# DLRM tower: embedding lookups, pairwise bilinear interactions, three-layer MLP

A Trainium2 kernel in raw Bass, and a series of changes to it. Each change is traced through the code, then its result is given.

The kernel takes 2048 rows in five blocks and fills `x_T`, the transposed embeddings of forty fields, by two routes: `turn` transposes rows gathered by GpSimd, and `look` multiplies one-hot tiles from `one_hot` with tables split into three bf16 terms. Each of 229 cycles handles one or two chunk pairs: `project` writes `U` on TensorE, `multiply` forms `prod` on VectorE, and `sum_up` adds it into `bank_z`, which ScalarE copies to `z` in `keep_z`. Most look and MLP parts are spread over the cycles by `MISC_AT`; these share the bank `misc`, which `keep_look` and `keep_mlp` empty. Each engine runs its own fixed program, and semaphores such as `multiplied`, `misc_kept`, `turn_kept`, `z_kept` and `ones_used` order the reuse of every slot.

## The inputs

The reference program's inputs, by name, type and shape:

~~~text
dense_ctx: float32 [2048, 16]
ids: int32 [2048, 40]
tbl_0: float32 [1000, 32]
tbl_1: float32 [12500, 32]
tbl_2: float32 [1250, 32]
tbl_3: float32 [1250, 32]
tbl_4: float32 [12500, 32]
tbl_5: float32 [125000, 32]
tbl_6: float32 [125000, 32]
tbl_7: float32 [125000, 32]
tbl_8: float32 [12500, 32]
tbl_9: float32 [1250, 32]
tbl_10: float32 [1000, 32]
tbl_11: float32 [12500, 32]
tbl_12: float32 [12500, 32]
tbl_13: float32 [12500, 32]
tbl_14: float32 [125000, 32]
tbl_15: float32 [125000, 32]
tbl_16: float32 [1250, 32]
tbl_17: float32 [125000, 32]
tbl_18: float32 [12500, 32]
tbl_19: float32 [12500, 32]
tbl_20: float32 [12500, 32]
tbl_21: float32 [12500, 32]
tbl_22: float32 [1250, 32]
tbl_23: float32 [1250, 32]
tbl_24: float32 [1000, 32]
tbl_25: float32 [12500, 32]
tbl_26: float32 [12500, 32]
tbl_27: float32 [1250, 32]
tbl_28: float32 [1250, 32]
tbl_29: float32 [12500, 32]
tbl_30: float32 [1000, 32]
tbl_31: float32 [12500, 32]
tbl_32: float32 [12500, 32]
tbl_33: float32 [12500, 32]
tbl_34: float32 [1000, 32]
tbl_35: float32 [12500, 32]
tbl_36: float32 [1250, 32]
tbl_37: float32 [1250, 32]
tbl_38: float32 [1000, 32]
tbl_39: float32 [1000, 32]
W_top1: float32 [796, 512]
b_top1: float32 [512]
W_top2: float32 [512, 256]
b_top2: float32 [256]
W_top3: float32 [256, 1]
L0_rec_bilinear_matrices: float32 [780, 32, 32]
~~~

## The kernel

This version passes the check below.

~~~python
import numpy as np
import concourse.bass as bass
import concourse.mybir as mybir
from contextlib import ExitStack
F32 = mybir.dt.float32
F16 = mybir.dt.float16
BF16 = mybir.dt.bfloat16
I32 = mybir.dt.int32
ALU = mybir.AluOpType
ACT = mybir.ActivationFunctionType
P = 128
FIELDS, DIM = 40, 32
BATCH, DENSE = 2048, 16
H1, H2 = 512, 256
CF = P // DIM
CHUNKS = FIELDS // CF
PAIRS = FIELDS * (FIELDS - 1) // 2
ROWS = [256, 512, 512, 512, 256]
OFF = [sum(ROWS[:o]) for o in range(len(ROWS))]
BLOCKS = len(ROWS)
NB = max(ROWS)
SUBS = NB // P
assert sum(ROWS) == BATCH
CHUNK_OF_STEP = [CHUNKS - 1 - c for c in range(CHUNKS)]
UNITS = [(a, J) for a in CHUNK_OF_STEP for J in range(CHUNKS - 1, a - 1, -1)]
NU = len(UNITS)
FIRST_UNIT = [UNITS.index((a, CHUNKS - 1)) for a in CHUNK_OF_STEP]
UPT = 8
ZT = (NU + UPT - 1) // UPT
DENSE_SLOT = UPT - 1
assert NU % UPT == UPT - 1 and DENSE == CF * CF
def slot_runs():
    runs = []
    for t in range(ZT):
        ks = range(t * UPT, min(NU, (t + 1) * UPT))
        for a in CHUNK_OF_STEP:
            js = [UNITS[k][1] for k in ks if UNITS[k][0] == a]
            if js:
                first = min(k for k in ks if UNITS[k][0] == a) - t * UPT
                runs.append((t, a, min(js), max(js), first))
    return runs
RUNS = slot_runs()
SLOT = {(a, J): slot + J - lo for _, a, lo, hi, slot in RUNS for J in range(lo, hi + 1)}
def rows_of(k):
    a, J = UNITS[k]
    return range(CF - 1) if a == J else range(CF)
def half_rows(ks, h):
    return [r for r in range(2 * h, 2 * h + 2) if any(r in rows_of(k) for k in ks)]
CYCLES, FIRST_CYCLE = [], []
for _o in range(BLOCKS):
    _k = 0
    FIRST_CYCLE.append(len(CYCLES))
    while _k < NU:
        _ks = [_k]
        while (len(_ks) * ROWS[_o] < NB and _ks[-1] + 1 < NU and (_ks[-1] + 1) % UPT
               and UNITS[_ks[-1] + 1][0] == UNITS[_k][0]):
            _ks.append(_ks[-1] + 1)
        CYCLES.append((_o, _ks))
        _k += len(_ks)
G = len(CYCLES)
FIRST_CYCLE.append(G)
CYCLE_OF = {(o, k): g for g, (o, ks) in enumerate(CYCLES) for k in ks}
def pair(i, j):
    return i * (FIELDS - 1) - i * (i - 1) // 2 + (j - i - 1)
W_WIDTH = [P * (CHUNKS - a) for a in CHUNK_OF_STEP]
W_START = [sum(W_WIDTH[:c]) for c in range(CHUNKS)]
W_COLS = sum(W_WIDTH)
W1_LOADS = []
for _t, _a, _lo, _hi, _slot in RUNS:
    for _i in range(CF * _a, CF * _a + CF):
        _j = max(CF * _lo, _i + 1)
        if _j < CF * _hi + CF:
            W1_LOADS.append((_t, DIM * (_i - CF * _a) + CF * _slot + _j - CF * _lo, pair(_i, _j), CF * _hi + CF - _j))
for _r in range(CF):
    W1_LOADS.append((ZT - 1, DIM * _r + CF * DENSE_SLOT, PAIRS + CF * _r, CF))
MLP_LOADS = len(W1_LOADS) + 4
KC, KP = 10, 125
GROUPS = [[36, 37, 38, 39], [0, 9, 2, 3], [28, 30, 34, 27], [16, 24, 22, 23]]
LOOKED = [f for fs in GROUPS for f in fs]
VOCAB = {0: 1000, 24: 1000, 30: 1000, 34: 1000, 38: 1000, 39: 1000, 2: 1250, 3: 1250, 9: 1250, 16: 1250,
         22: 1250, 23: 1250, 27: 1250, 28: 1250, 36: 1250, 37: 1250}
LOOKS = [[2, 3, 1]] + [[0, 2, 3, 1] if o <= 1 else [0, 1] for o in range(1, BLOCKS)]
LOOKED_IN = [[f for q in LOOKS[o] for f in GROUPS[q]] for o in range(BLOCKS)]
GATHERED = [[[f for f in range(CF) if CF * a + f not in LOOKED_IN[o]] for a in CHUNK_OF_STEP] for o in range(BLOCKS)]
REACH = [4, 1, 2, 1]
def runs(places):
    found = []
    for p in places:
        if found and p == found[-1][1] + 1 and p - found[-1][0] < REACH[found[-1][0]]:
            found[-1][1] = p
        else:
            found.append([p, p])
    return found
def looked_runs(q):
    found = []
    for s, field in enumerate(GROUPS[q]):
        J, f = divmod(field, CF)
        if (found and found[-1][0] == J and found[-1][1] + found[-1][3] == f
                and found[-1][3] < min(REACH[found[-1][1]], REACH[found[-1][2]])):
            found[-1][3] += 1
        else:
            found.append([J, f, s, 1])
    return found
MLP_DEPTH = [ZT] * (H1 // P) + [H1 // P] * (H2 // P) + [H2 // P]
RESULTS = len(MLP_DEPTH)
JOBS = [("look", 0, q) for q in LOOKS[0][:2]]
MISC_AT = {g: [] for g in range(-1, G)}
def place(job, parts, first, cycles):
    JOBS.append(job)
    for i in range(parts):
        MISC_AT[first + i * cycles // parts].append(job + (i,))
def shares(o):
    if o:
        wide = 3 in LOOKS[o]
        found = [(("mlp", o - 1, j), ZT, 5 if wide else 6) for j in range(H1 // P)]
        found[2:2] = [(("look", o, 1), KC, 6)]
        found = [(("look", o, 3), KC, 4)][:wide] + found
        found += [(("mlp", o - 1, j), MLP_DEPTH[j], w) for j, w in ((4, 3), (5, 3), (6, 1))]
    else:
        found = [(None, 0, 10), (("look", o, 1), KC, 9), (None, 0, 15)]
    return found + ([(("look", o + 1, q), KC, 8) for q in (0, 2) if q in LOOKS[o + 1]] if o + 1 < BLOCKS else [])
for _o in range(BLOCKS):
    _at, _n = 0, FIRST_CYCLE[_o + 1] - FIRST_CYCLE[_o] - 1
    for _job, _parts, _share in shares(_o):
        _cycles = max(3 if _job[0] == "look" else 1, _share * _n // (NU - 2)) if _job else _share * _n // (NU - 2)
        if _job:
            place(_job, _parts, FIRST_CYCLE[_o] + _at, _cycles)
        _at += _cycles
    assert _at <= _n
for _j in range(RESULTS):
    JOBS.append(("mlp", BLOCKS - 1, _j))
JOB = {job: n for n, job in enumerate(JOBS)}
JOB_PARTS = {job: KC if job[0] == "look" else MLP_DEPTH[job[2]] for job in JOBS}
LOOK_ORDER = [job[1:] for job in JOBS if job[0] == "look"]
LOOK_PART = {(o, q, k): n * KC + k for n, (o, q) in enumerate(LOOK_ORDER) for k in range(KC)}
TURN_AT = {g: [] for g in range(-2, G)}
for _o in range(BLOCKS):
    for _c in range(CHUNKS):
        if GATHERED[_o][_c]:
            TURN_AT[max(-2, CYCLE_OF[(_o, FIRST_UNIT[_c])] - (3 if _o else 2))].append((_o, _c))
TURNS = [t for g in range(-2, G) for t in TURN_AT[g]]
TURN = {t: n for n, t in enumerate(TURNS)}
U_SLOTS = 3
U_USERS = [("turn",) + t for t in TURN_AT[-2]]
for _g in range(-1, G):
    if _g + 1 < G:
        U_USERS += [("half", _g + 1, 0), ("half", _g + 1, 1)]
    U_USERS += [("turn",) + t for t in TURN_AT[_g]]
U_USE = {user: n for n, user in enumerate(U_USERS)}
X_SLOTS, R_SLOTS, P_SLOTS, Z_SLOTS, ONES = 13, 6, 6, 10, 4
def x_slot(o, J):
    return (o * CHUNKS + CHUNK_OF_STEP.index(J)) % X_SLOTS
def turned_with(slot, n):
    return sum((ROWS[o] // P) * len(GATHERED[o][c]) for o, c in TURNS[:n + 1] if TURN[(o, c)] % R_SLOTS == slot)
def dlrm_tower(nc, dense_ctx, ids, tables, W_top1, b_top1, W_top2, b_top2, W_top3, bil, out):
    with ExitStack() as ctx:
        def sb(name, shape, dt=F32):
            return ctx.enter_context(nc.sbuf_tensor(name, shape, dt))
        def ps(name, shape):
            return ctx.enter_context(nc.psum_tensor(name, shape, F32))
        def sem(name):
            return ctx.enter_context(nc.semaphore(name))
        NL = len(LOOKED)
        idx = sb("idx", [P, BATCH // P, FIELDS], I32)
        idx_f = sb("idx_f", [P, BATCH // P, NL])
        idx_T = sb("idx_T", [NL, BATCH], F16)
        idx_wide = sb("idx_wide", [KP, 2, CF, NB], F16)
        row_of = sb("row_of", [P, KC])
        row_of_i = sb("row_of_i", [P, KC], I32)
        tabs = sb("tabs", [P, NL, 3, KC * DIM], BF16)
        ones = sb("ones", [KP, ONES, CF, NB], BF16)
        rows = sb("rows", [P, R_SLOTS, SUBS, CF, DIM])
        x_T = sb("x_T", [P, X_SLOTS, NB])
        W = sb("W", [P, W_COLS])
        prod = sb("prod", [P, P_SLOTS, 2, NB])
        z = sb("z", [P, Z_SLOTS, NB])
        W1 = sb("W1", [P, ZT, H1])
        W2 = sb("W2", [P, H1 // P, H2])
        W3 = sb("W3", [P, H2 // P])
        b1 = sb("b1", [P, H1 // P])
        b2 = sb("b2", [P, H2 // P])
        h1 = sb("h1", [P, H1 // P, NB])
        h2 = sb("h2", [P, H2 // P, NB])
        y = sb("y", [1, NB])
        whole = [z[:, ZT:], h1[:], prod[:, 0:P_SLOTS // 2], prod[:, P_SLOTS // 2:]]
        flat = [whole[0].rearrange("p s n -> p (s n)"), whole[1].rearrange("p s n -> p (s n)"),
                whole[2].rearrange("p s r n -> p (s r n)"), whole[3].rearrange("p s r n -> p (s r n)")]
        stage = [part[:, 0:CF * KC * DIM].rearrange("p (f n) -> p f n", f=CF) for part in flat]
        dense = sb("dense", [P, SUBS, CF, DIM])
        ident = sb("ident", [P, P])
        select = sb("select", [P, 2 * DIM - CF])
        idx_rows = nc.dram_tensor("idx_rows", (NL, BATCH), F16).ap()
        U = ps("U", [P, 2 * U_SLOTS, NB])
        bank_z = ps("bank_z", [P, NB])
        misc = ps("misc", [P, NB])
        ids_loaded = sem("ids_loaded")
        W_zeroed, stage_zeroed, W1_zeroed = sem("W_zeroed"), sem("stage_zeroed"), sem("W1_zeroed")
        dense_zeroed, select_zeroed, constants = sem("dense_zeroed"), sem("select_zeroed"), sem("constants")
        ident_made, row_of_made = sem("ident_made"), sem("row_of_made")
        tabs_landed = [sem(f"tabs_landed{q}") for q in range(len(GROUPS))]
        hi_split, rest_made, mid_split, low_split = sem("hi_split"), sem("rest_made"), sem("mid_split"), sem("low_split")
        idx_f_made, idx_T_full, idx_T_made = sem("idx_f_made"), sem("idx_T_full"), sem("idx_T_made")
        first_stored, idx_stored = sem("first_stored"), sem("idx_stored")
        wide_landed = [sem(f"wide_landed{s}") for s in range(2)]
        row_of_f_made = sem("row_of_f_made")
        ones_made, ones_used = sem("ones_made"), sem("ones_used")
        gathered = [sem(f"gathered{s}") for s in range(R_SLOTS)]
        turned, turn_kept = sem("turned"), sem("turn_kept")
        W_landed = [sem(f"W_landed{c}") for c in range(CHUNKS)]
        mlp_loaded = sem("mlp_loaded")
        U_made, multiplied, summed = sem("U_made"), sem("multiplied"), sem("summed")
        z_kept = sem("z_kept")
        mlp_full, misc_kept = sem("mlp_full"), sem("misc_kept")
        y_stored = sem("y_stored")
        dense_loaded = sem("dense_loaded")
        block = ctx.enter_context(nc.Block())
        def group_cols(q):
            return slice(CF * q, CF * q + CF)
        split_order = LOOKS[0] + [0]
        def look_bank(o, q):
            return bank_z if (o, q) == (0, LOOKS[0][1]) else misc
        def last_use(n):
            o, c = divmod(n, CHUNKS)
            return 2 * (CYCLE_OF[(o, UNITS.index((0, CHUNK_OF_STEP[c])))] + 1)
        @block.sync
        def _(sp):
            sp.dma_start(idx[:], ids.rearrange("(t p) f -> p t f", p=P)).then_inc(ids_loaded, 16)
            def load_W(c):
                for r in range(CF):
                    i = CF * CHUNK_OF_STEP[c] + r
                    if i < FIELDS - 1:
                        sp.dma_start(W[r * DIM:(r + 1) * DIM, W_START[c] + (r + 1) * DIM:W_START[c] + W_WIDTH[c]
                                       ].rearrange("d (j e) -> d j e", e=DIM),
                                     bil[pair(i, i + 1):pair(i, FIELDS - 1) + 1].rearrange("j d e -> d j e")
                                     ).then_inc(W_landed[c], 16)
            def load_tabs(q):
                for s, f in enumerate(GROUPS[q]):
                    sp.dma_start(stage[q][0:VOCAB[f] // KC, s, :],
                                 tables[f].rearrange("(p k) d -> p (k d)", k=KC)).then_inc(tabs_landed[q], 16)
            def load_wide(n):
                o, q = LOOK_ORDER[n]
                if n >= 2:
                    sp.wait_ge(ones_made, (n - 1) * KC)
                if o == 1:
                    sp.wait_ge(idx_stored, 16)
                sp.dma_start(idx_wide[:, n % 2, :, 0:ROWS[o]],
                             idx_rows[group_cols(q), OFF[o]:OFF[o] + ROWS[o]].partition_broadcast(KP)
                             ).then_inc(wide_landed[n % 2], 16)
            def load_dense(o):
                if o:
                    sp.wait_ge(summed, FIRST_CYCLE[o])
                for t in range(ROWS[o] // P):
                    sp.dma_start(dense[:, t, :, CF * DENSE_SLOT:],
                                 dense_ctx[OFF[o] + t * P:OFF[o] + t * P + P, :].rearrange("p (r s) -> p r s", s=CF)
                                 ).then_inc(dense_loaded, 16)
            def store_y(o):
                sp.wait_ge(misc_kept, JOB[("mlp", o, RESULTS - 1)] + 1)
                sp.dma_start(out[OFF[o]:OFF[o] + ROWS[o], :].rearrange("n o -> o n"), y[0:1, 0:ROWS[o]]
                             ).then_inc(y_stored, 16)
            sp.wait_ge(stage_zeroed, 1)
            load_tabs(2)
            load_tabs(3)
            sp.wait_ge(W_zeroed, 1)
            load_W(0)
            sp.wait_ge(idx_T_made, 1)
            sp.dma_start(idx_rows[:, 0:ROWS[0]], idx_T[:, 0:ROWS[0]]).then_inc(first_stored, 16)
            load_W(1)
            sp.wait_ge(first_stored, 16)
            load_wide(0)
            load_wide(1)
            load_W(2)
            load_W(3)
            sp.wait_ge(idx_T_made, 2)
            sp.dma_start(idx_rows[:, ROWS[0]:], idx_T[:, ROWS[0]:]).then_inc(idx_stored, 16)
            load_W(4)
            load_wide(2)
            load_wide(3)
            sp.wait_ge(stage_zeroed, 2)
            load_tabs(1)
            load_W(5)
            load_tabs(0)
            for c in range(6, CHUNKS):
                load_W(c)
            sp.wait_ge(dense_zeroed, 1)
            load_dense(0)
            sp.wait_ge(W1_zeroed, 1)
            for t, row, at, n in W1_LOADS:
                sp.dma_start(W1[row:row + n, t, :], W_top1[at:at + n, :]).then_inc(mlp_loaded, 16)
            sp.dma_start(W2[:], W_top2.rearrange("(m p) n -> p m n", p=P)).then_inc(mlp_loaded, 16)
            with nc.allow_non_contiguous_dma(reason="biases and output column, a few values"):
                sp.dma_start(W3[:], W_top3.rearrange("(m p) o -> p (m o)", p=P)).then_inc(mlp_loaded, 16)
                sp.dma_start(b1[:], b_top1.rearrange("(m p) -> p m", p=P)).then_inc(mlp_loaded, 16)
                sp.dma_start(b2[:], b_top2.rearrange("(m p) -> p m", p=P)).then_inc(mlp_loaded, 16)
            for n in range(4, LOOK_ORDER.index((1, 1)) + 1):
                load_wide(n)
            for o in range(1, BLOCKS):
                load_dense(o)
                loads = [n for n, (b, _) in enumerate(LOOK_ORDER) if b == o + 1]
                for n in loads[:2]:
                    load_wide(n)
                store_y(o - 1)
                for n in loads[2:]:
                    load_wide(n)
            store_y(BLOCKS - 1)
            sp.wait_ge(y_stored, 16 * BLOCKS)
        @block.gpsimd
        def _(pool):
            nc.gpsimd.memset(ident[:], 0.0).then_inc(ident_made, 1)
            nc.gpsimd.iota(row_of_i[:], pattern=[[1, KC]], base=0, channel_multiplier=KC).then_inc(row_of_made, 1)
            pool.wait_ge(ident_made, 1)
            nc.gpsimd.affine_select(out=ident[:], in_=ident[:], compare_op=ALU.not_equal, fill=1.0, base=0,
                                    pattern=[[-1, P]], channel_multiplier=1).then_inc(ident_made, 1)
            pool.wait_ge(ids_loaded, 16)
            for n, (o, c) in enumerate(TURNS):
                if n >= R_SLOTS:
                    pool.wait_ge(turned, n - R_SLOTS + 1)
                for f in GATHERED[o][c]:
                    field = CF * CHUNK_OF_STEP[c] + f
                    for t in range(ROWS[o] // P):
                        nc.gpsimd.indirect_dma_start(
                            out=rows[:, n % R_SLOTS, t, f, :], out_offset=None, in_=tables[field][:, :],
                            in_offset=bass.IndirectOffsetOnAxis(
                                ap=idx[:, OFF[o] // P + t, field:field + 1], axis=0),
                        ).then_inc(gathered[n % R_SLOTS], 16)
        @block.scalar
        def _(act):
            def split_hi(q):
                act.wait_ge(tabs_landed[q], 16 * CF)
                nc.scalar.activation(tabs[0:KP, group_cols(q), 0, :], stage[q][0:KP], ACT.Copy).then_inc(hi_split, 1)
            def split_mid(q):
                act.wait_ge(rest_made, split_order.index(q) + 1)
                nc.scalar.activation(tabs[0:KP, group_cols(q), 1, :], stage[q][0:KP], ACT.Copy).then_inc(mid_split, 1)
            def keep_z(o, t):
                act.wait_ge(summed, CYCLE_OF[(o, min(NU, t * UPT + UPT) - 1)] + 1)
                at = o * ZT + t
                if at >= Z_SLOTS:
                    before = (at - Z_SLOTS) // ZT
                    act.wait_ge(mlp_full, before * RESULTS + H1 // P)
                nc.scalar.activation(z[:, at % Z_SLOTS, 0:ROWS[o]], bank_z[:, 0:ROWS[o]], ACT.Copy
                                     ).then_inc(z_kept, 1)
            def keep_turn(o, c):
                n, N = TURN[(o, c)], ROWS[o]
                at = 2 * (U_USE[("turn", o, c)] % U_SLOTS)
                if o * CHUNKS + c >= X_SLOTS:
                    act.wait_ge(multiplied, last_use(o * CHUNKS + c - X_SLOTS))
                act.wait_ge(turned, n + 1)
                for first, end in runs(GATHERED[o][c]):
                    lo, hi = DIM * first, DIM * end + DIM
                    last = nc.scalar.activation(x_T[lo:hi, x_slot(o, CHUNK_OF_STEP[c]), 0:N], U[lo:hi, at, 0:N],
                                                ACT.Copy)
                last.then_inc(turn_kept, 1)
            def keep_look(o, q):
                N, bank = ROWS[o], look_bank(o, q)
                act.wait_ge(ones_used, LOOK_PART[(o, q, KC - 1)] + 1)
                for J, f, s, count in looked_runs(q):
                    n = o * CHUNKS + CHUNK_OF_STEP.index(J)
                    if n >= X_SLOTS:
                        act.wait_ge(multiplied, last_use(n - X_SLOTS))
                    last = nc.scalar.activation(x_T[f * DIM:(f + count) * DIM, x_slot(o, J), 0:N],
                                                bank[s * DIM:(s + count) * DIM, 0:N], ACT.Copy)
                last.then_inc(misc_kept, 1)
            def keep_mlp(o, j, bank):
                N = ROWS[o]
                act.wait_ge(mlp_full, o * RESULTS + j + 1)
                if j < H1 // P:
                    done = nc.scalar.activation(h1[:, j, 0:N], bank[:, 0:N], ACT.Relu, bias=b1[:, j:j + 1])
                elif j < RESULTS - 1:
                    m = j - H1 // P
                    done = nc.scalar.activation(h2[:, m, 0:N], bank[:, 0:N], ACT.Relu, bias=b2[:, m:m + 1])
                else:
                    if o:
                        act.wait_ge(y_stored, o * 16)
                    done = nc.scalar.activation(y[0:1, 0:N], bank[0:1, 0:N], ACT.Copy)
                done.then_inc(misc_kept, 1)
            act.wait_ge(idx_T_full, 1)
            nc.scalar.activation(idx_T[:, 0:ROWS[0]], misc[0:NL, 0:ROWS[0]], ACT.Copy).then_inc(idx_T_made, 1)
            for q in LOOKS[0][:2]:
                split_hi(q)
            for q in LOOKS[0][:2]:
                split_mid(q)
            act.wait_ge(idx_T_full, 2)
            nc.scalar.activation(idx_T[:, ROWS[0]:], U[0:NL, 2:, :].rearrange("p b n -> p (b n)")[:, 0:BATCH - ROWS[0]],
                                 ACT.Copy).then_inc(idx_T_made, 1)
            for o, c in TURN_AT[-2]:
                keep_turn(o, c)
            for q in LOOKS[0][:2]:
                keep_look(0, q)
            split_at = {1: (split_hi, 1), 4: (split_mid, 1), 6: (split_hi, 0), 9: (split_mid, 0)}
            for g in range(-1, G + 1):
                if g >= 1:
                    o, ks = CYCLES[g - 1]
                    if ks[-1] % UPT == UPT - 1 or ks[-1] == NU - 1:
                        keep_z(o, ks[-1] // UPT)
                if g == G:
                    break
                if g in split_at:
                    split, q = split_at[g]
                    split(q)
                for kind, o, j, i in MISC_AT[g]:
                    if i == JOB_PARTS[(kind, o, j)] - 1:
                        if kind == "look":
                            keep_look(o, j)
                        else:
                            keep_mlp(o, j, misc)
                for o, c in TURN_AT[g]:
                    keep_turn(o, c)
            for j in range(RESULTS):
                keep_mlp(BLOCKS - 1, j, misc if j == 0 else U[:, j - 1, :])
        @block.vector
        def _(dve):
            for q in LOOKS[0][:2]:
                for s, f in enumerate(GROUPS[q]):
                    if VOCAB[f] < KC * KP:
                        zero = nc.vector.memset(stage[q][3 * DIM:, s, :], 0.0)
            zero.then_inc(stage_zeroed, 1)
            for c in range(CHUNKS):
                zero = nc.vector.memset(W[:, W_START[c]:W_START[c] + P], 0.0)
            zero.then_inc(W_zeroed, 1)
            dve.wait_ge(ids_loaded, 16)
            nc.vector.tensor_copy(idx_f[:, :, 8:10], idx[:, :, 28:31:2])
            nc.vector.tensor_copy(idx_f[:, :, 10:11], idx[:, :, 34:35])
            nc.vector.tensor_copy(idx_f[:, :, 11:12], idx[:, :, 27:28])
            nc.vector.tensor_copy(idx_f[:, :, 12:14], idx[:, :, 16:25:8])
            nc.vector.tensor_copy(idx_f[:, :, 14:16], idx[:, :, 22:24])
            nc.vector.tensor_copy(idx_f[:, :, 4:6], idx[:, :, 0:10:9])
            nc.vector.tensor_copy(idx_f[:, :, 6:8], idx[:, :, 2:4])
            nc.vector.tensor_copy(idx_f[:, :, 0:4], idx[:, :, 36:40]).then_inc(idx_f_made, 1)
            dve.wait_ge(row_of_made, 1)
            nc.vector.tensor_copy(row_of[:], row_of_i[:]).then_inc(row_of_f_made, 1)
            nc.vector.memset(select[:], 0.0).then_inc(select_zeroed, 1)
            nc.vector.memset(dense[:], 0.0).then_inc(dense_zeroed, 1)
            dve.wait_ge(select_zeroed, 1)
            for s in range(CF):
                at = CF * (UPT - 1) + s
                last = nc.vector.memset(select[s * DIM:(s + 1) * DIM, at:at + 1], 1.0)
            last.then_inc(constants, 1)
            nc.vector.memset(W1[:], 0.0).then_inc(W1_zeroed, 1)
            def split_rest(q):
                dve.wait_ge(hi_split, split_order.index(q) + 1)
                nc.vector.tensor_tensor(stage[q][0:KP], stage[q][0:KP], tabs[0:KP, group_cols(q), 0, :], ALU.subtract
                                        ).then_inc(rest_made, 1)
            def split_low(q):
                dve.wait_ge(mid_split, split_order.index(q) + 1)
                nc.vector.tensor_tensor(tabs[0:KP, group_cols(q), 2, :], stage[q][0:KP],
                                        tabs[0:KP, group_cols(q), 1, :], ALU.subtract).then_inc(low_split, 1)
            def one_hot(o, q, k):
                N, n, w = ROWS[o], LOOK_PART[(o, q, k)], LOOK_ORDER.index((o, q))
                if k == 0:
                    dve.wait_ge(wide_landed[w % 2], 16 * (w // 2 + 1))
                if n >= ONES:
                    dve.wait_ge(ones_used, n - ONES + 1)
                nc.vector.tensor_scalar(ones[:, n % ONES, :, 0:N], idx_wide[:, w % 2, :, 0:N],
                                        row_of[0:KP, k:k + 1], None, ALU.is_equal).then_inc(ones_made, 1)
            def multiply(g, h):
                o, ks = CYCLES[g]
                N, R = ROWS[o], len(half_rows(ks, h))
                at = 2 * (U_USE[("half", g, h)] % U_SLOTS)
                if 2 * g + h >= P_SLOTS:
                    dve.wait_ge(summed, (2 * g + h - P_SLOTS) // 2 + 1)
                dve.wait_ge(U_made, 2 * g + h + 1)
                slots = [x_slot(o, UNITS[k][1]) for k in ks]
                m = 0
                while m < len(ks):
                    n = 1
                    while m + n < len(ks) and slots[m + n] == slots[m] + n:
                        n += 1
                    last = nc.vector.tensor_tensor(
                        prod[:, (2 * g + h) % P_SLOTS, 0:R, m * N:(m + n) * N].rearrange("p r (m n) -> p r m n", m=n),
                        U[:, at:at + R, m * N:(m + n) * N].rearrange("p r (m n) -> p r m n", m=n),
                        x_T[:, slots[m]:slots[m] + n, 0:N].unsqueeze(1).to_broadcast([P, R, n, N]), ALU.mult)
                    m += n
                last.then_inc(multiplied, 1)
            for q in (1, 0):
                for s, f in enumerate(GROUPS[q]):
                    if VOCAB[f] < KC * KP:
                        zero = nc.vector.memset(stage[q][3 * DIM:, s, :], 0.0)
            zero.then_inc(stage_zeroed, 1)
            for q in LOOKS[0][:2]:
                split_rest(q)
            for q in LOOKS[0][:2]:
                split_low(q)
            dve.wait_ge(row_of_f_made, 1)
            for q in LOOKS[0][:2]:
                for k in range(KC):
                    one_hot(0, q, k)
            dve.wait_ge(low_split, 2)
            split_at = {2: (split_rest, 1), 5: (split_low, 1), 7: (split_rest, 0), 10: (split_low, 0)}
            for g in range(G):
                multiply(g, 0)
                multiply(g, 1)
                if g in split_at:
                    split, q = split_at[g]
                    split(q)
                for kind, o, q, k in MISC_AT.get(g + 1, []):
                    if kind == "look":
                        one_hot(o, q, k)
        @block.tensor
        def _(pe):
            def look(o, q, k):
                N, bank = ROWS[o], look_bank(o, q)
                n, job = LOOK_PART[(o, q, k)], JOB[("look", o, q)]
                if k == 0 and job >= 2:
                    pe.wait_ge(misc_kept, job)
                if o == 0 and k == 0:
                    pe.wait_ge(low_split, split_order.index(q) + 1)
                if o == 1 and k == 0 and q == 0:
                    pe.wait_ge(low_split, len(split_order))
                pe.wait_ge(ones_made, n + 1)
                for part in range(3):
                    for s in range(CF):
                        last = nc.tensor.matmul(bank[s * DIM:(s + 1) * DIM, 0:N],
                                                tabs[0:KP, CF * q + s, part, k * DIM:(k + 1) * DIM],
                                                ones[:, n % ONES, s, 0:N],
                                                start=(k == 0 and part == 0), stop=(k == KC - 1 and part == 2),
                                                skip_group_check=True)
                last.then_inc(ones_used, 1)
            def wait_U(user):
                n = U_USE[user]
                if n >= U_SLOTS:
                    prior = U_USERS[n - U_SLOTS]
                    if prior[0] == "half":
                        pe.wait_ge(multiplied, 2 * prior[1] + prior[2] + 1)
                    else:
                        pe.wait_ge(turn_kept, TURN[prior[1:]] + 1)
                return 2 * (n % U_SLOTS)
            def turn(o, c):
                n = TURN[(o, c)]
                at = wait_U(("turn", o, c))
                pe.wait_ge(gathered[n % R_SLOTS], 16 * turned_with(n % R_SLOTS, n))
                for t in range(ROWS[o] // P):
                    for f in GATHERED[o][c]:
                        last = nc.tensor.matmul(U[f * DIM:(f + 1) * DIM, at, t * P:(t + 1) * P],
                                                rows[:, n % R_SLOTS, t, f, :], ident[:], start=True, stop=True,
                                                skip_group_check=True)
                last.then_inc(turned, 1)
            def project(g):
                o, ks = CYCLES[g]
                N, a = ROWS[o], UNITS[ks[0]][0]
                c = CHUNK_OF_STEP.index(a)
                if ks[0] == FIRST_UNIT[c]:
                    if GATHERED[o][c]:
                        pe.wait_ge(turn_kept, TURN[(o, c)] + 1)
                    for q in LOOKS[o]:
                        if any(f // CF == a for f in GROUPS[q]):
                            pe.wait_ge(misc_kept, JOB[("look", o, q)] + 1)
                    if o == 0:
                        pe.wait_ge(W_landed[c], 16 * (CF if c else CF - 1))
                first = wait_U(("half", g, 0))
                second = wait_U(("half", g, 1))
                for h, at in enumerate((first, second)):
                    for m, k in enumerate(ks):
                        at_W = W_START[c] + (UNITS[k][1] - a) * P
                        for r in half_rows(ks, h):
                            last = nc.tensor.matmul(U[:, at + r % 2, m * N:(m + 1) * N],
                                                    W[r * DIM:(r + 1) * DIM, at_W:at_W + P],
                                                    x_T[r * DIM:(r + 1) * DIM, x_slot(o, a), 0:N],
                                                    start=True, stop=True, skip_group_check=True)
                    last.then_inc(U_made, 1)
            def sum_up(g):
                o, ks = CYCLES[g]
                N, t = ROWS[o], ks[0] // UPT
                if g == 0:
                    pe.wait_ge(misc_kept, JOB[("look", 0, LOOKS[0][1])] + 1)
                elif ks[0] % UPT == 0:
                    pe.wait_ge(z_kept, o * ZT + t)
                pe.wait_ge(multiplied, 2 * g + 2)
                for m, k in enumerate(ks):
                    slot = SLOT[UNITS[k]]
                    sel = select[:, CF * (UPT - 1 - slot):CF * (UPT - 1 - slot) + DIM]
                    for r in rows_of(k):
                        users = [q for q in range(t * UPT, min(NU, t * UPT + UPT)) if r in rows_of(q)]
                        last = nc.tensor.matmul(bank_z[r * DIM:(r + 1) * DIM, 0:N], sel,
                                                prod[:, (2 * g + r // 2) % P_SLOTS, r % 2, m * N:(m + 1) * N],
                                                start=(k == users[0]), stop=(k == users[-1] and t < ZT - 1),
                                                skip_group_check=True)
                if ks[-1] == NU - 1:
                    pe.wait_ge(dense_loaded, 16 * sum(ROWS[:o + 1]) // P)
                    for h in range(N // P):
                        for r in range(CF):
                            last = nc.tensor.matmul(bank_z[r * DIM:(r + 1) * DIM, h * P:(h + 1) * P],
                                                    dense[:, h, r, :], ident[:], start=False, stop=True,
                                                    skip_group_check=True)
                last.then_inc(summed, 1)
            def mlp(o, j, t, bank):
                N, depth = ROWS[o], MLP_DEPTH[j]
                if o == 0 and j == 0 and t == 0:
                    pe.wait_ge(mlp_loaded, 16 * MLP_LOADS)
                if j == 0:
                    pe.wait_ge(z_kept, o * ZT + t + 1)
                for q in range(CF if j < RESULTS - 1 else 1):
                    if j < H1 // P:
                        lhs = W1[:, t, j * P + q * DIM:j * P + (q + 1) * DIM]
                        rhs = z[:, (o * ZT + t) % Z_SLOTS, 0:N]
                    elif j < RESULTS - 1:
                        m = j - H1 // P
                        lhs = W2[:, t, m * P + q * DIM:m * P + (q + 1) * DIM]
                        rhs = h1[:, t, 0:N]
                    else:
                        lhs, rhs = W3[:, t:t + 1], h2[:, t, 0:N]
                    res = bank[q * DIM:(q + 1) * DIM, 0:N] if j < RESULTS - 1 else bank[0:1, 0:N]
                    last = nc.tensor.matmul(res, lhs, rhs, start=(t == 0), stop=(t == depth - 1),
                                            skip_group_check=True)
                if t == depth - 1:
                    last.then_inc(mlp_full, 1)
            pe.wait_ge(ident_made, 2)
            pe.wait_ge(idx_f_made, 1)
            first = ROWS[0] // P
            for t in range(first):
                last = nc.tensor.matmul(misc[0:NL, t * P:(t + 1) * P], idx_f[:, t, :], ident[:], start=True, stop=True,
                                        skip_group_check=True)
            last.then_inc(idx_T_full, 1)
            for t in range(first, BATCH // P):
                at, row = (t - first) % SUBS, 2 + (t - first) // SUBS
                last = nc.tensor.matmul(U[0:NL, row, at * P:(at + 1) * P], idx_f[:, t, :], ident[:],
                                        start=True, stop=True, skip_group_check=True)
            last.then_inc(idx_T_full, 1)
            for o, c in TURN_AT[-2]:
                turn(o, c)
            for q in LOOKS[0][:2]:
                for k in range(KC):
                    look(0, q, k)
            pe.wait_ge(idx_T_made, 2)
            pe.wait_ge(constants, 1)
            for g in range(-1, G):
                if g + 1 < G:
                    project(g + 1)
                if g >= 1:
                    sum_up(g - 1)
                for kind, o, j, i in MISC_AT[g]:
                    if kind == "look":
                        look(o, j, i)
                    else:
                        if i == 0:
                            pe.wait_ge(misc_kept, JOB[(kind, o, j)])
                        mlp(o, j, i, misc)
                for o, c in TURN_AT[g]:
                    turn(o, c)
            sum_up(G - 1)
            o, n = BLOCKS - 1, JOB[("mlp", BLOCKS - 1, 0)]
            pe.wait_ge(misc_kept, n)
            for t in range(ZT):
                for j in range(H1 // P):
                    mlp(o, j, t, misc if j == 0 else U[:, j - 1, :])
            for t in range(H1 // P):
                pe.wait_ge(misc_kept, n + t + 1)
                for j in (4, 5):
                    mlp(o, j, t, U[:, j - 1, :])
            for t in range(H2 // P):
                pe.wait_ge(misc_kept, n + 4 + t + 1)
                mlp(o, 6, t, U[:, 5, :])
def kernel(**inputs):
    import concourse.bacc as bacc
    from concourse.bass_utils import run_bass_kernel_spmd
    nc = bacc.Bacc("TRN2", target_bir_lowering=False, num_devices=1)
    arrays, args = {}, {}
    for name, value in inputs.items():
        a = np.ascontiguousarray(value)
        arrays["in_" + name] = a
        args[name] = nc.dram_tensor("in_" + name, a.shape, mybir.dt.from_np(a.dtype), kind="ExternalInput").ap()
    out = nc.dram_tensor("out_y", (BATCH, 1), F32, kind="ExternalOutput").ap()
    dlrm_tower(nc, args["dense_ctx"], args["ids"], [args[f"tbl_{f}"] for f in range(FIELDS)], args["W_top1"],
               args["b_top1"], args["W_top2"], args["b_top2"], args["W_top3"], args["L0_rec_bilinear_matrices"], out)
    r = run_bass_kernel_spmd(nc, [arrays], core_ids=[0])
    return r.results[0]["out_y"]
~~~

## The check

Each version is built for the chip and then run in the instruction-level simulator with its race detector on. The run must end, and the outputs must be finite and agree with the reference within bounds. A version can fail by a data race (a PSUM bank conflict among them), a semaphore race, a deadlock, NaN or inf, wrong values, a read of memory that it has not written, or a refusal by the build. The simulator fills memory that was never written with NaN and refuses most reads of bytes that still belong to an earlier tile.

## Change 1, to the kernel above

~~~diff
--- before.py
+++ after.py
@@ -86,7 +86,7 @@
 def runs(places):
     found = []
     for p in places:
-        if found and p == found[-1][1] + 1 and p - found[-1][0] < REACH[found[-1][0]]:
+        if found and p == found[-1][1] + 1:
             found[-1][1] = p
         else:
             found.append([p, p])
@@ -122,7 +122,7 @@
 for _o in range(BLOCKS):
     _at, _n = 0, FIRST_CYCLE[_o + 1] - FIRST_CYCLE[_o] - 1
     for _job, _parts, _share in shares(_o):
-        _cycles = max(3 if _job[0] == "look" else 1, _share * _n // (NU - 2)) if _job else _share * _n // (NU - 2)
+        _cycles = max(1, _share * _n // (NU - 2)) if _job else _share * _n // (NU - 2)
         if _job:
             place(_job, _parts, FIRST_CYCLE[_o] + _at, _cycles)
         _at += _cycles
~~~

The change lets runs join consecutive gathered fields without the REACH limit and lowers the least window of a look job from three cycles to one. Two things are to be checked: whether each keep_turn copy from U to x_T has a partition count allowed at its start partition, and whether the one_hot parts placed in any cycle fit the ONES slots before ones_used must advance.

`GATHERED[0][3]` belongs to chunk 6, fields 24 to 27. Block 0 looks up 24 and 27, so the list is [1, 2], and `runs` yields it as one run. `keep_turn` then copies `lo, hi = DIM * first, DIM * end + DIM`, rows 32 to 95, from `U` to `x_T`. The legal spans are 128 partitions from partition 0, 64 from 64, and 32 from 32 or 96, which `REACH = [4, 1, 2, 1]` states in fields. This copy takes 64 from 32. Chunks 9, 8 and 7 come earlier in the scalar program and stay legal; chunk 4's [1, 2, 3], 96 partitions from 32, breaks the same rule two steps later.

The smallest look quotient is 6 * 31 // 53, three cycles in block 4, and the others are 4 to 8, so a floor of one never binds. Ten parts over three cycles fall as 4, 3 and 3, and `ONES` is 4. `one_hot` for part n needs part n - 4 used, which lies in an earlier cycle. That place holds, but the build refuses chunk 6's copy.

Verdict: the build refuses it.

Result: the version was refused by the build.

~~~text
AssertionError: Activation input 0 (U) accesses 64 partitions starting at partition 32; an SBUF/PSUM operand of a non-DMA instruction must start at partition 0 (up to 128 partitions), 64 (up to 64) or 32 or 96 (up to 32)
  line 661, in kernel: dlrm_tower(nc, args["dense_ctx"], args["ids"], [args[f"tbl_{f}"] for f in range(FIELDS)], args["W_top1"],
  line 325, in dlrm_tower: @block.scalar
  line 406, in _: keep_turn(o, c)
  line 349, in keep_turn: last = nc.scalar.activation(x_T[lo:hi, x_slot(o, CHUNK_OF_STEP[c]), 0:N], U[lo:hi, at, 0:N],
~~~

## Change 2, to the kernel above

~~~diff
--- before.py
+++ after.py
@@ -122,7 +122,7 @@
 for _o in range(BLOCKS):
     _at, _n = 0, FIRST_CYCLE[_o + 1] - FIRST_CYCLE[_o] - 1
     for _job, _parts, _share in shares(_o):
-        _cycles = max(3 if _job[0] == "look" else 1, _share * _n // (NU - 2)) if _job else _share * _n // (NU - 2)
+        _cycles = max(4 if _job[0] == "look" else 1, _share * _n // (NU - 2)) if _job else _share * _n // (NU - 2)
         if _job:
             place(_job, _parts, FIRST_CYCLE[_o] + _at, _cycles)
         _at += _cycles
~~~

The change raises the least window of a look job, used when MISC_AT is filled, from three cycles to four. Two things are to be checked: whether keep_look fills its x_T slots before project and multiply read them in every block, and whether the mlp_full count that keep_z awaits can be reached without the z_kept increment that this keep_z gives.

The look quotients are 5, 4, 4 in block 0 and 4, 6 or 8 in blocks 1 to 3, so the floor widens one window, look (4, 1), where 6 * 31 // 53 is 3. It fills cycles 203 to 206. Its wait for old readers needs multiplies through cycle 193. Its first reader, chunk 2, is `project(214)`, in PE iteration 213, behind `pe.wait_ge(misc_kept, JOB[("look", o, q)] + 1)`; `multiply` follows by `U_made`. The tightest other look in `MISC_AT`, (1, 3), ends in cycle 35, and `project(38)` stands in iteration 37. Every slot is filled first.

`keep_z(4, 3)` has `at` 31 and awaits `mlp_full` 25, the end of mlp (3, 3), which moves to cycles 210 to 212. ACT reaches this `keep_z` in iteration 216. Its increment makes `z_kept` 32, first awaited by `sum_up(216)` in PE iteration 217. PE has issued mlp (3, 3) five iterations earlier, needing `keep_mlp(3, 2)` from ACT iteration 209. In blocks 1 to 3 the same job ends in cycles 61, 116 and 171, against ACT iterations 64, 119 and 174. The count never depends on the increment.

Verdict: it passes the check.

Result: the version passed the check.

## Change 3, on top of change 2

~~~diff
--- before.py
+++ after.py
@@ -110,19 +110,18 @@
     for i in range(parts):
         MISC_AT[first + i * cycles // parts].append(job + (i,))
 def shares(o):
+    wide = o + 1 < BLOCKS and 2 in LOOKS[o + 1]
     if o:
-        wide = 3 in LOOKS[o]
         found = [(("mlp", o - 1, j), ZT, 5 if wide else 6) for j in range(H1 // P)]
-        found[2:2] = [(("look", o, 1), KC, 6)]
-        found = [(("look", o, 3), KC, 4)][:wide] + found
+        found[2:2] = [(("look", o, 1), KC, 7 if wide else 6)]
         found += [(("mlp", o - 1, j), MLP_DEPTH[j], w) for j, w in ((4, 3), (5, 3), (6, 1))]
     else:
-        found = [(None, 0, 10), (("look", o, 1), KC, 9), (None, 0, 15)]
-    return found + ([(("look", o + 1, q), KC, 8) for q in (0, 2) if q in LOOKS[o + 1]] if o + 1 < BLOCKS else [])
+        found = [(None, 0, 10), (("look", o, 1), KC, 9), (None, 0, 5)]
+    return found + ([(("look", o + 1, q), KC, 6 if wide else 8) for q in LOOKS[o + 1][:-1]] if o + 1 < BLOCKS else [])
 for _o in range(BLOCKS):
     _at, _n = 0, FIRST_CYCLE[_o + 1] - FIRST_CYCLE[_o] - 1
     for _job, _parts, _share in shares(_o):
-        _cycles = max(4 if _job[0] == "look" else 1, _share * _n // (NU - 2)) if _job else _share * _n // (NU - 2)
+        _cycles = max(1, _share * _n // (NU - 2)) if _job else _share * _n // (NU - 2)
         if _job:
             place(_job, _parts, FIRST_CYCLE[_o] + _at, _cycles)
         _at += _cycles
~~~

The change rewrites shares so that block 0 hosts all but the last look of block 1, with new window shares, and lowers the least look window to one cycle. Two things are to be checked: whether the one_hot parts in each cycle fit the ONES slots, and whether the multiplied count keep_look awaits is reachable without any keep_z or keep_turn queued behind it.

In block 0 `_n` is 31, so share 6 gives 3 cycles: look (1, 0) gets cycles 12 to 14, (1, 2) 15 to 17 and (1, 3) 18 to 20. Ten parts over three cycles fall as 4, 3 and 3; no look window is shorter, and `ONES` is 4. Part n needs part n - 4, from an earlier cycle, so the slots suffice by count.

`keep_look(1, 2)` stands in ACT iteration 17. Field 27 lies in chunk 6, so `n` is 13 and `last_use(0)` applies: unit (0, 9) is cycle 26, hence `multiplied` 54. PE iteration 18 issues `project(19)`, then look (1, 3), job 5, awaits `misc_kept` 5, which this `keep_look` gives; it is 4. DVE ends `multiply(18)` at `multiplied` 38, then `one_hot` for part 54 awaits `ones_used` 51, while PE has used 50.

ACT waits for DVE, DVE for PE, and PE for ACT. `keep_z(0, 3)` and `keep_turn(0, 8)`, queued behind in iteration 19, would also block `sum_up(19)` and `project(21)`, but in PE iteration 20; PE parks two iterations sooner.

Verdict: it deadlocks.

Result: the version deadlocked.

~~~text
DeadlockException: Deadlock detected!
simulate(): machine quiescent with 11 timeline(s) still parked — deadlock:
  Core 0: ACT waits for DVE, DVE waits for PE, PE waits for ACT.
  Core 0: ACT is stuck at I-1782 (Activation, kernel.py:358): multiplied (Sem147) is 38 and must be >= 54. DVE I-2389 (TensorTensor, kernel.py:466) would add 1, but comes 4 instructions after I-2382, where DVE is stuck; 419 more instructions would add to it.
  Core 0: DVE is stuck at I-2382 (TensorScalarPtr, kernel.py:451): ones_used (Sem126) is 50 and must be >= 51. PE I-4881 (Matmult, kernel.py:510) would add 1, but comes 12 instructions after I-4869, where PE is stuck; 79 more instructions would add to it.
[cut]
~~~
